# A change to a kernel

A Trainium2 kernel in raw Bass. Each change is traced through the code before it is run; then its result is given, and at the end why.

## The inputs

The reference program's inputs, by name, type and shape:

~~~text
x: float32 [128, 32, 512]
itok_B_78_3631: int32 [128]
itok_B_0_15: int32 [128]
itok_B_2_6: int32 [128]
L0_cond_log_dt: float32 [32]
L0_cond_C: float32 [32, 64, 2]
L0_cond_log_A_real: float32 [32, 64]
L0_cond_A_imag: float32 [32, 64]
L0_cond_D: float32 [32]
L1_cond_weights: float32 [16, 32, 32]
L2_cond_weights: float32 [16, 32, 32]
L3_cond_W_gate: float32 [1376, 512]
L3_cond_W_up: float32 [1376, 512]
L3_cond_W_down: float32 [512, 1376]
L3_cond_A_gate: float32 [1, 16, 16, 512]
L3_cond_B_gate: float32 [1, 16, 1376, 16]
L3_cond_A_up: float32 [1, 16, 16, 512]
L3_cond_B_up: float32 [1, 16, 1376, 16]
L3_cond_A_down: float32 [1, 16, 16, 1376]
L3_cond_B_down: float32 [1, 16, 512, 16]
~~~

## The kernel

This version passes the check below. Parts that the changes do not touch are left out, as marked.

~~~python
import math
from contextlib import ExitStack
import concourse.bass as bass
from concourse import mybir
ALU = mybir.AluOpType
ACT = mybir.ActivationFunctionType
F32 = mybir.dt.float32
F32R = mybir.dt.float32r
I32 = mybir.dt.int32
SP, ACTE = mybir.EngineType.SP, mybir.EngineType.Activation
B, C, T = 128, 32, 512
NS = 64
NCOND = 16
F = 1376
NA, RANK = 16, 16
P = 128
KT = T // P
FT = -(-F // P)
FTAIL = F - (FT - 1) * P
FP = FT * P
UI, UN = 32, T // 32
GB = P // C
NG = 2
BB = NG * GB
TB = BB * C
NBLK = B // BB
WGU = 2 * KT * FP
TN = GB * C
NT = B // GB
PAIRS = ((8, 11), (0, 4), (4, 8))
FW = {q: min(b * P, F) - a * P for q, (a, b) in enumerate(PAIRS)}
NAG = 2 * GB * RANK
KW = 2 * F + NAG
OFF_U = F + NAG
NAD = GB * RANK
DW = NAD + T + NAD
DH = (NAD + T) // 2
WA, WAD, WB, WBD = RANK * 2 * KT, RANK * FT, FT * 2 * P, T
WDJ = ((0, 4), (4, 8), (8, 11))
NW = 2 * KT + len(WDJ)
ROUND = 12582912.0
PIC = 3.1415925
# ... lines 43 to 46 left out
K_ID, K_BLK = 0, 128
K_N = 384
K_T, K_PU, K_PV, K_S = 0, 512, 528, 560
K_PN = 568
NTP = 4
NUW = 6
NWE, NUE = 6, 10
NW_KF, NW_T, NW_MLP = 4, 40, 30
UCOLS, VCOLS = C * UN, C * UI
X_SB = UCOLS
X_SBH = UCOLS + C
X_V = UCOLS + 2 * C
X_COS = X_V + VCOLS
X_CB = X_COS + UCOLS
X_N = X_CB + C
def cond_resid_kernel(nc, xT, x, lens, idx, ssm, dskip, cst, cstp, w1t, w2, wall, ta, tad, tb, tbd, out):
    kpad = nc.dram_tensor("kpad", (C, P + T), F32, kind="Internal").ap()
    x1p = nc.dram_tensor("x1p", (B * C, T), F32, kind="Internal").ap()
    tm_d = nc.dram_tensor("tm_d", (NCOND, C, 2, C), F32, kind="Internal").ap()
    x1p_bct = x1p.rearrange("(b c) t -> b c t", c=C)
    ctx = ExitStack()
    with ctx:
        def sem(name):
            return ctx.enter_context(nc.semaphore(name))
        def sbin(stack):
            return lambda name, shape, dt=F32: stack.enter_context(nc.sbuf_tensor(name, shape, dt))
        ps = ctx.enter_context(nc.psum_tensor("ps", [P, 8, 512], F32))
        gub = [ps[:, n, :] for n in range(4)]
        atp = ps[:, 4, :]
        misc = ps[:, 5, :]
        acc = [ps[:, 6 + n, 0:DH] for n in range(2)]
# ... lines 78 to 80 left out
        def split_buffers(name, shape):
            hi = sbin(ctx)(name + "_hi", shape, F32R)
            with ExitStack() as raw_only:
                raw = sbin(raw_only)(name + "_raw", shape)
            return hi, raw, sbin(ctx)(name + "_lo", shape, F32R)
        sb = sbin(ctx)
# ... lines 87 to 90 left out
        odd = sb("odd", [P, 1])
        mask4 = sb("mask4", [P, GB])
        wbd = sb("wbd", [P, 2, 2, P], F32R)
        wg_hi, wg_raw, wg_lo = split_buffers("wg", [P, KT, KW])
        with ExitStack() as early:
            ua = sbin(early)("ua", [P, NUW, 2, KT * B])
        wd_hi = sbin(ctx)("wd_hi", [P, FT, DW], F32R)
# ... lines 98 to 102 left out
        sb = sbin(ctx)
        mk = sb("mk", [P, T])
        prep = ExitStack()
        sb = sbin(prep)
        wms = sb("wms", [C, NCOND, 2, C])
        w1s = sb("w1s", [C, NCOND, C])
        w2s = sb("w2s", [C, NCOND, C])
        prep.close()
        sb = sbin(ctx)
        brs = [sb("braw0", [P, 4 * 2 * P])]
        bdraw = sb("bdraw", [P, T])
        mask = sb("mask", [P, GB * RANK])
        agraw = sb("agraw", [P, GB * WA])
        adraw = sb("adraw", [P, GB * WAD])
        x1_hi, xa, x1_lo = split_buffers("x1", [P, T])
        x1s = [x1_hi, x1_lo]
        xb = sb("xb", [P, T])
        prep = ExitStack()
        sb = sbin(prep)
        csp = sb("csp", [P, K_PN])
        pk = sb("pk", [P, 5, C])
# ... lines 124 to 129 left out
        zer = sb("zer", [C, P])
        kf = sb("kf", [UN, C, UI])
        prep.close()
        conv = ExitStack()
        sb = sbin(conv)
        tr = sb("tr", [P, NTP, 2, T])
        yo = sb("yo", [P, 2, 2, T])
        ux = sb("ux", [P, C // 2 - 2 * NUW, 2, KT * B])
        conv.close()
        sb = sbin(ctx)
        brs.append(sb("braw1", [P, 4 * 2 * P]))
        bst = sb("bst", [P, 2, 4 * 2 * P], F32R)
        bdst = sb("bdst", [P, T], F32R)
        x3n = sb("x3n", [P, 2, T])
        x3s = [sb("x3_hi", [P, KT, TN], F32R), sb("x3_lo", [P, KT, TN], F32R)]
        act_t = sb("act_t", [P, T])
        ats = [sb("at_hi", [P, T], F32R), sb("at_lo", [P, T], F32R)]
        tm = sb("tm", [P, 2, P])
        ts2 = [sb("t_hi", [P, 2, P], F32R), sb("t_lo", [P, 2, P], F32R)]
        tdm = sb("tdm", [P, P])
        tds = [sb("td_hi", [P, P], F32R), sb("td_lo", [P, P], F32R)]
        outb = sb("outb", [P, T])
        names = """pk cst cstp small lens w12 zer kf kout wm wms tst tt0 tt1 tt2 tt3 x0
            a1 da dch ph tg kuv kps whi wlo wlv y
            ev yst0 yst1 wz msk
            xin xsum x1hi x1lo wbd x3mm x3n x3t x3hi x3lo
# ... lines 156 to 159 left out
        def at(eng, value):
            return value if isinstance(value, int) else eng.snap(value)
        ident = cs[:, K_ID:K_ID + P]
        tvals = csp[:, K_T:K_T + T]
        def u_pair(q):
            return (ub[:, q] if q < NUW else ua[:, q - NUW] if q < 2 * NUW else ux[:, q - 2 * NUW])
        def load_toeplitz(eng, q):
            src = kpad[2 * q:2 * q + 2, 0:T]
            src = bass.AP(src.tensor, src.offset, [[1, P], [P + T, 2], [1, T]])
            eng.dma_start(tr[:, q % NTP], src).then_inc(s[f"tt{q % NTP}"], 16)
        def load_u(eng, q):
            eng.dma_start(u_pair(q), xT[2 * q:2 * q + 2].rearrange("c p w -> p c w")).then_inc(s[f"u{q}"], 16)
        def entries(engine, i, which, count, lo, hi):
            row = ixs[0:1, bass.ds((i * 2 + which) * BB + lo, hi - lo)]
            _, values = nc.values_load_multi_w_load_instructions(row, engines=(engine,), min_val=0, max_val=count - 1)
            return [bass.ds(v, 1) for v in values]
        pu = csp[:, K_PU:K_PU + UN]
        pv = csp[:, K_PV:K_PV + UI]
        def outer(eng, dst, col, powers, n):
            return eng.tensor_tensor(dst.rearrange("p (h n) -> p h n", n=n),
                                     sm[:, col, :].unsqueeze(2).to_broadcast([P, C, n]),
                                     powers.unsqueeze(1).to_broadcast([P, C, n]), ALU.mult)
        def w_part(gate_up, down, n):
            if n < 2 * KT:
                u, k = n // KT, n % KT
                return gate_up[:, k, u * OFF_U:u * OFF_U + F]
            j0, j1 = WDJ[n - 2 * KT]
            return down[:, j0:j1, NAD:NAD + T]
        def w_hbm(n):
            if n < 2 * KT:
                return wall[:, n * FP:n * FP + F]
            j0, j1 = WDJ[n - 2 * KT]
            return wall[:, WGU + j0 * T:WGU + j1 * T].rearrange("p (j t) -> p j t", t=T)
        def ad_slot(tile, p):
            o = (NAD + T) * p
            return tile[:, :, o:o + NAD]
        def ag_view(tile, u):
            o = F + u * NAD
            return tile[:, :, o:o + NAD].rearrange("p k (b r) -> p k b r", r=RANK)
        def ag_from(u):
            return agraw[:].rearrange("p (b r u k) -> p u k b r", b=GB, u=2, k=KT)[:, u]
        def ad_view(tile, p):
            return ad_slot(tile, p).rearrange("p j (b r) -> p j b r", r=RANK)
        def ad_from():
            return adraw[:].rearrange("p (b r j) -> p j b r", b=GB, j=FT)
        def b_view(p, q):
            n = PAIRS[q][1] - PAIRS[q][0]
            return bst[:, (p + q) % 2, 0:n * 2 * P].rearrange("p (u j f) -> p j u f", u=2, f=P)
        def b_from(p, q):
            n = PAIRS[q][1] - PAIRS[q][0]
            return brs[(p + q) % 2][:, 0:n * 2 * P].rearrange("p (j u f) -> p j u f", u=2, f=P)
        block = ctx.enter_context(nc.Block())
        @block.sync
        def _(sp):
            sp.dma_start(pk[:], ssm).then_inc(s["pk"], 16)
            sp.dma_start(csp[:], cstp).then_inc(s["cstp"], 16)
            sp.dma_start(cs[:], cst[:, 0:P]).then_inc(s["cst"], 16)
            sp.dma_start(w1s[:], w1t).then_inc(s["w12"], 16)
            sp.dma_start(w2s[:], w2).then_inc(s["w12"], 16)
            sp.dma_start(dsk[:], dskip).then_inc(s["small"], 16)
            sp.dma_start(leni[:], lens).then_inc(s["lens"], 16)
            sp.dma_start(ixs[:], idx).then_inc(s["small"], 16)
            def load_w(n):
                sp.dma_start(w_part(wg_raw, wd_raw, n), w_hbm(n)).then_inc(s[f"wl{n}"], 16)
            for n in range(NWE):
                load_w(n)
                load_u(sp, n)
            for q in range(NWE, NUE):
                load_u(sp, q)
            sp.wait_ge(s["wms"], 2)
            sp.dma_start(tm_d.rearrange("s c l d -> c s l d"), wms[:]).then_inc(s["tst"], 16)
            def load_wbd(t, e, p):
                if t is not None:
                    sp.wait_ge(s["x3mm"], t)
                for b in range(GB):
                    p0, p1 = b * C, (b + 1) * C
                    sp.dma_start(wbd[p0:p1, p, :, p0:p1].bitcast(F32), tm_d[e[b]].rearrange("a c l d -> (a c) l d")
                                 ).then_inc(s["wbd"], 16)
            def load_x(t):
                row = at(sp, t * TN)
                sp.wait_ge(s["x3mm"], t)
                sp.dma_start(xa[:], x1p[bass.ds(row, TN), :]).then_inc(s["xin"], 16)
                sp.dma_start(xb[:], x[bass.ds(row, TN), :]).then_inc(s["xin"], 16)
            def load_ag(t, e, first=False):
                if not first:
                    sp.wait_ge(s["aglo"], t)
                for b in range(GB):
                    sp.dma_start(agraw[:, b * WA:(b + 1) * WA], ta[e[b]].rearrange("a p w -> (a p) w")
                                 ).then_inc(s["ag"], 16)
            def load_ad(t, e, first=False):
                if not first:
                    sp.wait_ge(s["adlo"], t)
                for b in range(GB):
                    sp.dma_start(adraw[:, b * WAD:(b + 1) * WAD], tad[e[b]].rearrange("a p w -> (a p) w")
                                 ).then_inc(s["ad"], 16)
            def load_b(t, e, p, q, free=None):
                if free is not None:
                    sp.wait_ge(s["blo"], free)
                    sp.sem_inc(s["bfree"], 1)
                o, w = PAIRS[q][0] * 2 * P, (PAIRS[q][1] - PAIRS[q][0]) * 2 * P
                for b in range(GB):
                    rows = tb[e[b], :, o:o + w].rearrange("a k w -> (a k) w")
                    sp.dma_start(brs[(p + q) % 2][b * 2 * RANK:(b + 1) * 2 * RANK, 0:w],
                                 rows.unsqueeze(1).to_broadcast([RANK, 2, w])).then_inc(s[f"b{(p + q) % 2}"], 16)
            def load_bd(t, e, first=False):
                if not first:
                    sp.wait_ge(s["bdlo"], t)
                for b in range(GB):
                    rows = tbd[e[b]].rearrange("a k w -> (a k) w")
                    sp.dma_start(bdraw[b * 2 * RANK:(b + 1) * 2 * RANK, :],
                                 rows.unsqueeze(1).to_broadcast([RANK, 2, T])).then_inc(s["bd"], 16)
            def store_out(t):
                row = at(sp, t * TN)
                sp.wait_ge(s["evac"], t + 1)
                sp.dma_start(out[bass.ds(row, TN), :], outb[:]).then_inc(s["ost"], 16)
            def tile_io(t, p, here, there, mixes, first=False, last=False):
# ... lines 276 to 280 left out
                    load_ad(t + 1, there)
                    load_wbd(t if not first else None, mixes, 1 - p)
                    load_b(t + 1, there, 1 - p, 0, t * 3 + 2)
                if not first:
                    store_out(t - 1)
                if not last:
                    load_b(t + 1, there, 1 - p, 1, t * 3 + 3)
                    load_bd(t + 1, there)
            def block_io(i, first=False, last=False):
                here = entries(SP, i, 0, NA, 0, BB)
                there = None if last else entries(SP, i + 1, 0, NA, 0, GB)
                mixes = entries(SP, i, 1, NCOND, GB, BB)
                after = None if last else entries(SP, i + 1, 1, NCOND, 0, GB)
                if first:
                    load_b(0, here[0:GB], 0, 1)
                tile_io(i * 2, 0, here[0:GB], here[GB:], mixes, first=first)
                tile_io(i * 2 + 1, 1, here[GB:], there, after, last=last)
            sp.wait_ge(s["kout"], 32)
            for q in range(NTP):
                load_toeplitz(sp, q)
            sp.wait_ge(s["small"], 32)
            sp.wait_ge(s["wz"], 1)
            sp.wait_ge(s["tst"], 16)
            here = entries(SP, 0, 0, NA, 0, GB)
            mixes = entries(SP, 0, 1, NCOND, 0, GB)
            def alongside(q):
                if q < 2 * KT - NWE:
                    load_w(NWE + q)
                if 1 <= q <= C // 2 - NUE:
                    load_u(sp, NUE + q - 1)
                if q == NUW - 1:
                    for n in range(2 * KT, NW):
                        load_w(n)
                if q == NUW + 1:
                    load_wbd(None, mixes, 0)
                    sp.dma_start(xb[:], x[0:TN, :]).then_inc(s["x0"], 16)
                if q == NUW + 2:
                    load_ag(0, here, True)
                if q == NUW + 3:
                    load_b(0, here, 0, 0)
                if q == NUW + 4:
                    load_ad(0, here, True)
                if q == NUW + 5:
                    load_bd(0, here, True)
            def to_tile(c):
                sp.dma_start(xa[c:P:C, :], yo[0:GB, c // 2 % 2, c % 2, :]).then_inc(s["x0"], 16)
            def store_y(q):
                sp.dma_start(x1p_bct[:, 2 * q:2 * q + 2, :], yo[:, q % 2]).then_inc(s[f"yst{q % 2}"], 16)
            for q in range(C // 2 - 2):
                sp.wait_ge(s["ev"], 2 * q + 2)
                store_y(q)
                if q + NTP < C // 2:
                    load_toeplitz(sp, q + NTP)
                alongside(q)
            sp.wait_ge(s["ev"], C - 2)
            store_y(C // 2 - 2)
            to_tile(C - 4)
            to_tile(C - 3)
            sp.wait_ge(s["yst0"], 16 * (C // 4 - 1))
            sp.wait_ge(s["yst1"], 16 * (C // 4 - 1))
            for b in range(GB):
                sp.dma_start(xa[b * C:b * C + C - 4, :], x1p[b * C:b * C + C - 4, :]).then_inc(s["x0"], 16)
            sp.wait_ge(s["ev"], C - 1)
            to_tile(C - 2)
            sp.wait_ge(s["ev"], C)
            to_tile(C - 1)
            store_y(C // 2 - 1)
            sp.wait_ge(s["x0"], 16 * (5 + GB))
            sp.wait_ge(s["yst0"], 16 * C // 4)
            sp.wait_ge(s["yst1"], 16 * C // 4)
            block_io(0, first=True)
            with sp.Fori(1, NBLK - 1) as i:
# ... lines 353 to 357 left out
        def _(pool):
            nc.gpsimd.memset(zer[:], 0.0).then_inc(s["zer"], 1)
            nc.gpsimd.memset(wbd[:].bitcast(F32), 0.0).then_inc(s["wz"], 1)
            def w_low(n):
                pool.wait_ge(s["whi"], n + 1)
                nc.gpsimd.tensor_tensor(w_part(wg_lo, wd_lo, n), w_part(wg_raw, wd_raw, n),
                                        w_part(wg_hi, wd_hi, n).bitcast(F32), ALU.subtract).then_inc(s["wlo"], 1)
            pool.wait_ge(s["kf"], 1)
            for n in (0, 1, 2, 3, 4, 5, 8, 9, 10):
                w_low(n)
            sub = nc.gpsimd.tensor_tensor
            def x_sum(t):
                pool.wait_ge(s["xin"], t * 32)
                sub(xa[:], xa[:], xb[:], ALU.add).then_inc(s["xsum"], 1)
            def x1_low(t):
                pool.wait_ge(s["x1hi"], t + 1)
                sub(x1_lo[:], xa[:], x1_hi[:].bitcast(F32), ALU.subtract).then_inc(s["x1lo"], 1)
            def ag_low(t):
                pool.wait_ge(s["aghi"], t + 1)
                for u in range(2):
                    last = sub(ag_view(wg_lo, u), ag_from(u), ag_view(wg_hi, u).bitcast(F32), ALU.subtract)
                last.then_inc(s["aglo"], 1)
            def ad_low(t, p):
                pool.wait_ge(s["adhi"], t + 1)
                sub(ad_view(wd_lo, p), ad_from(), ad_view(wd_hi, p).bitcast(F32), ALU.subtract).then_inc(s["adlo"], 1)
            def b_low(t, p, q):
                pool.wait_ge(s["bhi"], t * 3 + q + 1)
                v = b_view(p, q)
                sub(v, b_from(p, q), v.bitcast(F32), ALU.subtract).then_inc(s["blo"], 1)
            def bd_low(t):
                pool.wait_ge(s["bdhi"], t + 1)
                sub(bdst[:], bdraw[:], bdst[:].bitcast(F32), ALU.subtract).then_inc(s["bdlo"], 1)
            ag_low(0)
            ad_low(0, 0)
            b_low(0, 0, 0)
            def tile_lows(t, p, last=False):
                if not last:
                    x_sum(t + 1)
                b_low(t, p, 1)
                if not last:
                    ag_low(t + 1)
                    x1_low(t + 1)
                b_low(t, p, 2)
                bd_low(t)
                if not last:
                    ad_low(t + 1, 1 - p)
                    b_low(t + 1, 1 - p, 0)
            with pool.Fori(0, NBLK - 1) as i:
                tile_lows(i * 2, 0)
                tile_lows(i * 2 + 1, 1)
            tile_lows(NT - 2, 0)
            tile_lows(NT - 1, 1, last=True)
        @block.scalar
        def _(act):
            def w_high(chunks):
                for n in chunks:
                    act.wait_ge(s[f"wl{n}"], 16)
                    nc.scalar.activation(w_part(wg_hi, wd_hi, n), w_part(wg_raw, wd_raw, n), ACT.Copy
                                         ).then_inc(s["whi"], 1)
# ... lines 417 to 419 left out
            nc.scalar.activation(sm[:, 4, :], sm[:, 2, :], ACT.Tanh, scale=0.5).then_inc(s["a1"], 1)
            act.wait_ge(s["cstp"], 16)
            for h in range(C):
                last = nc.scalar.activation(ex[:, h, :], csp[:, K_PU:K_PU + UN + UI], ACT.Exp, scale=sm[:, 2, h:h + 1])
# ... lines 424 to 428 left out
            nc.scalar.activation(xs[:, X_V:X_COS], xs[:, X_V:X_COS], ACT.Sin, bias=csp[:, K_S + 3:K_S + 4]
                                 ).then_inc(s["tg"], 1)
            act.wait_ge(s["wm"], 1)
            wm3 = wmp.rearrange("c (s d) -> c s d", d=C)
            nc.scalar.activation(wms[:, :, 0, :].bitcast(F32R), wm3, ACT.Copy).then_inc(s["wms"], 1)
            w_high(range(1, NWE))
            act.wait_ge(s["kf"], 1)
            act.dma_start(kpad[:, P - 1:P - 1 + T].rearrange("h (i j) -> i h j", j=UI), kf[:]).then_inc(s["kout"], 16)
            w_high(range(NWE, 2 * KT))
            act.wait_ge(s["y"], 4 * NUW)
            w_high(range(8, NW))
            copy = nc.scalar.activation
            def x1_high(t):
                act.wait_ge(s["xsum"], t + 1)
                copy(x1_hi[:], xa[:], ACT.Copy).then_inc(s["x1hi"], 1)
            def x3_copy(t, p):
                act.wait_ge(s["x3mm"], t + 1)
                copy(x3n[:, p, :], misc, ACT.Copy).then_inc(s["x3n"], 1)
            def x3_high(t):
                act.wait_ge(s["x3t"], t + 1)
                copy(x3s[0][:].rearrange("p k n -> p (k n)"), misc, ACT.Copy).then_inc(s["x3hi"], 1)
            def ag_high(t, first=False):
                act.wait_ge(s["ag"], (t + 1) * 16 * GB)
                if not first:
                    act.wait_ge(s["la"], t)
                for u in range(2):
                    last = copy(ag_view(wg_hi, u), ag_from(u), ACT.Copy)
                last.then_inc(s["aghi"], 1)
            def ad_high(t, p, free=None):
                act.wait_ge(s["ad"], (t + 1) * 16 * GB)
                if free is not None:
                    act.wait_ge(s["td"], free)
                copy(ad_view(wd_hi, p), ad_from(), ACT.Copy).then_inc(s["adhi"], 1)
            def b_high(t, p, q, free=None):
                slot = (p + q) % 2
                act.wait_ge(s[f"b{slot}"], (t * 3 + q - slot) * 8 * GB + 16 * GB)
                if free is not None:
                    act.wait_ge(s["gu"], free)
                copy(b_view(p, q), b_from(p, q), ACT.Copy, scale=odd[:, 0:1]).then_inc(s["bhi"], 1)
            def bd_high(t, first=False):
                act.wait_ge(s["bd"], (t + 1) * 16 * GB)
                if not first:
                    act.wait_ge(s["accd"], t)
                copy(bdst[:], bdraw[:], ACT.Copy, scale=odd[:, 0:1]).then_inc(s["bdhi"], 1)
            def silu(t, p, q):
                w = FW[q]
                act.wait_ge(s["gu"], t * 3 + q + 1)
                copy(act_t[:, 0:w], gub[2 * ((p + q) % 2)][:, 0:w], ACT.Silu).then_inc(s["silu"], 1)
            def a_high(t, q):
                n = PAIRS[q][1] - PAIRS[q][0]
                act.wait_ge(s["att"], t * 3 + q + 1)
                copy(ats[0][:, 0:n * P], atp[:, 0:n * P], ACT.Copy).then_inc(s["ahi"], 1)
            def t_high(t):
                act.wait_ge(s["tmt"], t + 1)
                copy(ts2[0][:].rearrange("p u n -> p (u n)"), misc[:, 0:2 * P], ACT.Copy).then_inc(s["thi2"], 1)
            def td_high(t):
                act.wait_ge(s["tdt"], t + 1)
                copy(tds[0][:], misc[:, 0:P], ACT.Copy).then_inc(s["tdhi"], 1)
            ag_high(0, True)
            ad_high(0, 0)
            x1_high(0)
            act.wait_ge(s["y"], C)
            act.wait_ge(s["yst0"], 16 * C // 4)
            act.wait_ge(s["yst1"], 16 * C // 4)
            x3_copy(0, 0)
            x3_high(0)
            act.wait_ge(s["msk"], 1)
            b_high(0, 0, 0)
            def tile_act(t, p, first=False, last=False):
                if not first:
                    silu(t - 1, 1 - p, 2)
                    a_high(t - 1, 2)
                t_high(t)
                b_high(t, p, 1, None if first else t * 3)
                silu(t, p, 0)
                if not first:
                    td_high(t - 1)
                a_high(t, 0)
                if not last:
                    ag_high(t + 1)
                    x1_high(t + 1)
                b_high(t, p, 2, t * 3 + 1)
                silu(t, p, 1)
                bd_high(t, first)
                a_high(t, 1)
                if not last:
                    x3_copy(t + 1, 1 - p)
                    ad_high(t + 1, 1 - p, None if first else t)
                    b_high(t + 1, 1 - p, 0, t * 3 + 2)
                    x3_high(t + 1)
# ... lines 519 to 529 left out
        def _(dve):
            chain = [0]
            def link(ins):
                chain[0] += 1
                ins.then_inc(s["dch"], 1)
                dve.wait_ge(s["dch"], chain[0])
            V = nc.vector
            def w_low(n):
                dve.wait_ge(s["whi"], n + 1)
                V.tensor_tensor(w_part(wg_lo, wd_lo, n), w_part(wg_raw, wd_raw, n),
                                w_part(wg_hi, wd_hi, n).bitcast(F32), ALU.subtract).then_inc(s["wlv"], 1)
            def v(n):
                return sm[:, n, :]
            DT, EA, A_, BI, TH = 0, 1, 2, 3, 4
# ... lines 544 to 589 left out
            def pair(n):
                return sm[:, n:n + 2, :]
            def twice(a):
                return a.unsqueeze(1).to_broadcast([P, 2, C])
# ... lines 594 to 620 left out
            link(V.scalar_tensor_tensor(out=v(QQ), in0=v(TI), scalar=sre, in1=v(T2), op0=ALU.mult, op1=ALU.add))
            dve.wait_ge(s["a1"], 2)
            dve.wait_ge(s["tg"], 2)
            V.tensor_tensor(xs[:, X_V:X_COS].rearrange("p (h n) -> p h n", n=UI),
                            xs[:, X_V:X_COS].rearrange("p (h n) -> p h n", n=UI), ex[:, :, UN:UN + UI], ALU.mult)
# ... lines 626 to 630 left out
                                 v(PP).unsqueeze(2).to_broadcast([P, C, UN]), ALU.mult))
            link(V.tensor_tensor(kk[:, 0:UCOLS], kk[:, UCOLS:2 * UCOLS], kk[:, 0:UCOLS], ALU.subtract))
            V.tensor_tensor(us3, us3, ex[:, :, 0:UN], ALU.mult).then_inc(s["kuv"], 1)
            dve.wait_ge(s["wms"], 1)
            V.tensor_tensor(wms[:, :, 1, :].bitcast(F32R), wmp.rearrange("c (s d) -> c s d", d=C),
                            wms[:, :, 0, :], ALU.subtract).then_inc(s["wms"], 1)
            for n in range(2):
                dve.wait_ge(s["kps"], n + 1)
                last = V.tensor_scalar(kf[:].rearrange("i h j -> i (h j)")[:, n * 512:(n + 1) * 512], kp[n], 2.0,
                                       None, ALU.mult)
            link(last)
            dve.wait_ge(s["small"], 32)
            d0 = kf[0:1, :, 0:1].rearrange("i h j -> i (h j)")
            V.tensor_tensor(d0, d0, dsk[:], ALU.add).then_inc(s["kf"], 1)
            link(V.tensor_scalar(atp[:, 2 * P:3 * P], ident, 0.0, None, ALU.mult))
            link(V.tensor_reduce(odd[:], ident.rearrange("p (n e) -> p n e", e=2)[:, :, 1:2], mybir.AxisListType.XY, ALU.add))
            link(V.tensor_reduce(mask4[:], ident.rearrange("p (b e) -> p b e", b=GB), mybir.AxisListType.X, ALU.add))
            V.tensor_scalar(mask[:].rearrange("p (b r) -> p b r", b=GB), mask4[:].unsqueeze(2).to_broadcast([P, GB, RANK]),
                            0.5, None, ALU.mult).then_inc(s["msk"], 1)
            dve.wait_ge(s["msk"], 1)
            for h in range(C):
                q = h // 2
                if h in (10, 12):
                    w_low(NWE + (h - 10) // 2)
                dve.wait_ge(s["y"], h + 1)
                if q >= 2:
                    dve.wait_ge(s[f"yst{q % 2}"], 16 * (q // 2))
                V.tensor_tensor(yo[:, q % 2, h % 2, :], yp[h % 4], mk[:], ALU.mult).then_inc(s["ev"], 1)
            tt = V.tensor_tensor
            def x3_low(t):
                dve.wait_ge(s["x3hi"], t + 1)
                tt(x3s[1][:].rearrange("p k n -> p (k n)"), misc, x3s[0][:].rearrange("p k n -> p (k n)").bitcast(F32),
                   ALU.subtract).then_inc(s["x3lo"], 1)
            def t_mask(t, p):
                dve.wait_ge(s["la"], t + 1)
                dup = [2, NAD, 2]
                tt(tm[:].rearrange("p u (n e) -> p u n e", e=2),
                   gub[2 * (p % 2)][:, FW[0]:FW[0] + NAG].rearrange("p (u n) -> p u n", u=2).unsqueeze(3).to_broadcast([P] + dup),
                   mask[:].unsqueeze(1).unsqueeze(3).to_broadcast([P] + dup), ALU.mult).then_inc(s["tm"], 1)
            def t_low(t):
                dve.wait_ge(s["thi2"], t + 1)
                tt(ts2[1][:].rearrange("p u n -> p (u n)"), misc[:, 0:2 * P],
                   ts2[0][:].rearrange("p u n -> p (u n)").bitcast(F32), ALU.subtract).then_inc(s["tlo2"], 1)
            def act_mul(t, p, q):
                w = FW[q]
                dve.wait_ge(s["silu"], t * 3 + q + 1)
                tt(act_t[:, 0:w], act_t[:, 0:w], gub[2 * ((p + q) % 2) + 1][:, 0:w], ALU.mult).then_inc(s["mul"], 1)
            def a_low(t, q):
                n = PAIRS[q][1] - PAIRS[q][0]
                dve.wait_ge(s["ahi"], t * 3 + q + 1)
                tt(ats[1][:, 0:n * P], atp[:, 0:n * P], ats[0][:, 0:n * P].bitcast(F32), ALU.subtract
                   ).then_inc(s["alo"], 1)
            def td_mask(t, p):
                dve.wait_ge(s["td"], t + 1)
                cols = acc[0][:, 0:NAD] if p == 0 else acc[1][:, DH - NAD:DH]
                dup = [NAD, 2]
                tt(tdm[:].rearrange("p (n e) -> p n e", e=2), cols.unsqueeze(2).to_broadcast([P] + dup),
                   mask[:].unsqueeze(2).to_broadcast([P] + dup), ALU.mult).then_inc(s["tdm"], 1)
            def td_low(t):
                dve.wait_ge(s["tdhi"], t + 1)
                tt(tds[1][:], misc[:, 0:P], tds[0][:].bitcast(F32), ALU.subtract).then_inc(s["tdlo"], 1)
            def out_sum(t, p, stored=None):
                dve.wait_ge(s["accd"], t + 1)
                if stored is not None:
                    dve.wait_ge(s["ost"], stored)
                cut = DH - NAD if p == 0 else DH
                left = acc[0][:, NAD:DH] if p == 0 else acc[0]
                right = acc[1] if p == 0 else acc[1][:, 0:DH - NAD]
                tt(outb[:, 0:cut], left, x3n[:, p, 0:cut], ALU.add)
                tt(outb[:, cut:T], right, x3n[:, p, cut:T], ALU.add).then_inc(s["evac"], 1)
            dve.wait_ge(s["x0"], 16 * (5 + GB))
            tt(xa[:], xa[:], xb[:], ALU.add).then_inc(s["xsum"], 1)
            dve.wait_ge(s["x1hi"], 1)
            tt(x1_lo[:], xa[:], x1_hi[:].bitcast(F32), ALU.subtract).then_inc(s["x1lo"], 1)
            x3_low(0)
            def tile_dve(t, p, first=False, second=False, last=False):
                if not first:
                    act_mul(t - 1, 1 - p, 2)
                t_mask(t, p)
                if not first:
                    a_low(t - 1, 2)
                t_low(t)
                if not first:
                    td_mask(t - 1, 1 - p)
                act_mul(t, p, 0)
                if not first:
                    td_low(t - 1)
                a_low(t, 0)
                if not first:
                    out_sum(t - 1, 1 - p, None if second else (t - 1) * 16)
                act_mul(t, p, 1)
                a_low(t, 1)
                if not last:
                    x3_low(t + 1)
# ... lines 725 to 737 left out
        def _(pe):
# ... lines 739 to 742 left out
            for c in range(NCOND):
# ... lines 744 to 747 left out
                last = mm(o, idc, idc, start=False, stop=True)
            last.then_inc(s["wm"], 1)
            pe.wait_ge(s["kuv"], 1)
            for h in range(C):
# ... lines 752 to 756 left out
            PASSES = ((0, 0), (0, 1), (1, 0))
            def keep_warm(bank, n):
                for _ in range(n):
                    mm(bank[:, 0:2 * P], wg_hi[:, 0, 0:P], wg_hi[:, 0, 0:2 * P], start=True, stop=True)
            pe.wait_ge(s["whi"], 1)
            pe.wait_ge(s["wms"], 2)
            keep_warm(misc, NW_KF)
            pe.wait_ge(s["kf"], 1)
            keep_warm(misc, NW_T)
            for h in range(C):
                q = h // 2
                if h % 2 == 0:
                    pe.wait_ge(s[f"u{q}"], 16)
                    pe.wait_ge(s[f"tt{q % NTP}"], 16 * (q // NTP) + 16)
                if h >= 4:
                    pe.wait_ge(s["ev"], h - 3)
                for c in range(KT):
                    last = mm(yp[h % 4][:, c * P:T], u_pair(q)[:, h % 2, c * P:(c + 1) * P],
# ... lines 775 to 777 left out
            wds = [wd_hi, wd_lo]
            def mix(t, p):
                pe.wait_ge(s["x1hi"], t + 1)
                pe.wait_ge(s["wbd"], (t + 1) * 16 * GB)
                mm(misc, wbd[:, p, 0, :], x1_hi[:], start=True, stop=False)
                mm(misc, wbd[:, p, 1, :], x1_hi[:], start=False, stop=False)
                pe.wait_ge(s["x1lo"], t + 1)
                mm(misc, wbd[:, p, 0, :], x1_lo[:], start=False, stop=True).then_inc(s["x3mm"], 1)
            def x3_turn(t, p):
                pe.wait_ge(s["x3n"], t + 1)
                for k in range(KT):
                    last = nc.tensor.transpose(misc[:, k * P:(k + 1) * P], x3n[:, p, k * P:(k + 1) * P], ident)
                last.then_inc(s["x3t"], 1)
            def chunk(p, q, u):
                bank = gub[2 * ((p + q) % 2) + u]
                w = FW[q]
                o = u * OFF_U + PAIRS[q][0] * P
                n = w + NAG if (q == 0 and u == 0) else w
                for k in range(KT):
                    for a, b in PASSES:
                        last = mm(bank[:, 0:n], x3s[a][:, k, :], wgs[b][:, k, o:o + n],
                                  start=(k == 0 and a + b == 0), stop=False, skip_group_check=True)
                return last
            def lora_b(t, p, q):
                pe.wait_ge(s["blo"], t * 3 + q + 1)
                w = FW[q]
                n = (PAIRS[q][1] - PAIRS[q][0]) * P
                for u in range(2):
                    for a in range(2):
                        last = mm(gub[2 * ((p + q) % 2) + u][:, 0:w], ts2[a][:, u, :],
                                  bst[:, (p + q) % 2, u * n:u * n + w], start=False, stop=(a == 1),
                                  skip_group_check=True)
                last.then_inc(s["gu"], 1)
            def t_turn(t):
                pe.wait_ge(s["tm"], t + 1)
                for u in range(2):
                    last = nc.tensor.transpose(misc[:, u * P:(u + 1) * P], tm[:, u, :], ident)
                last.then_inc(s["tmt"], 1)
            def td_turn(t):
                pe.wait_ge(s["tdm"], t + 1)
                nc.tensor.transpose(misc[:, 0:P], tdm[:], ident).then_inc(s["tdt"], 1)
            def a_turn(t, q):
                pe.wait_ge(s["mul"], t * 3 + q + 1)
                j0, j1 = PAIRS[q]
                for j in range(j0, j1):
                    m = P if j < FT - 1 else FTAIL
                    o = (j - j0) * P
                    last = nc.tensor.transpose(atp[0:m, o:o + P], act_t[:, o:o + m], ident)
                last.then_inc(s["att"], 1)
            def down(t, p, q):
                pe.wait_ge(s["alo"], t * 3 + q + 1)
                j0, j1 = PAIRS[q]
                for j in range(j0, j1):
                    m = P if j < FT - 1 else FTAIL
                    for a, b in PASSES:
                        for h in range(2):
                            o = NAD * p + h * DH
                            last = mm(acc[h], ats[a][0:m, (j - j0) * P:(j - j0 + 1) * P], wds[b][0:m, j, o:o + DH],
                                      start=(q == 0 and j == j0 and a + b == 0), stop=False, skip_group_check=True)
                if q == 2:
                    last.then_inc(s["td"], 1)
            def lora_b_down(t, p):
                pe.wait_ge(s["tdlo"], t + 1)
                pe.wait_ge(s["bdlo"], t + 1)
                cut = DH - NAD if p == 0 else DH
                left = acc[0][:, NAD:DH] if p == 0 else acc[0]
                right = acc[1] if p == 0 else acc[1][:, 0:DH - NAD]
                for a in range(2):
                    mm(left, tds[a][:], bdst[:, 0:cut], start=False, stop=(a == 1), skip_group_check=True)
                    last = mm(right, tds[a][:], bdst[:, cut:T], start=False, stop=(a == 1), skip_group_check=True)
                last.then_inc(s["accd"], 1)
            keep_warm(atp, NW_MLP)
            mix(0, 0)
            keep_warm(atp, 4)
            x3_turn(0, 0)
            keep_warm(atp, 10)
            pe.wait_ge(s["ev"], C)
            pe.wait_ge(s["wlo"], 6)
            pe.wait_ge(s["wlv"], 2)
            def tile_pe(t, p, first=False, last=False):
                pe.wait_ge(s["x3lo"], t + 1)
                pe.wait_ge(s["aglo"], t + 1)
                chunk(p, 0, 0).then_inc(s["la"], 1)
                if not first:
                    a_turn(t - 1, 2)
                chunk(p, 0, 1)
                t_turn(t)
                if not first:
                    down(t - 1, 1 - p, 2)
                pe.wait_ge(s["tlo2"], t + 1)
                lora_b(t, p, 0)
                chunk(p, 1, 0)
                if not first:
                    td_turn(t - 1)
                a_turn(t, 0)
                chunk(p, 1, 1)
                if not first:
                    lora_b_down(t - 1, 1 - p)
                lora_b(t, p, 1)
                chunk(p, 2, 0)
                if not first:
                    pe.wait_ge(s["evac"], t)
                else:
                    pe.wait_ge(s["wlo"], 9)
                pe.wait_ge(s["adlo"], t + 1)
                down(t, p, 0)
                a_turn(t, 1)
                if not last:
                    mix(t + 1, 1 - p)
                chunk(p, 2, 1)
                lora_b(t, p, 2)
                if not last:
                    x3_turn(t + 1, 1 - p)
                down(t, p, 1)
# ... lines 892 to 902 left out
def kernel(**inputs):
# ... lines 904 to 910 left out
    def twice(a):
        return np.concatenate([a.T, a.T], axis=0)
    ssm = np.stack([np.broadcast_to(g["L0_cond_log_dt"], (P, C)), twice(g["L0_cond_log_A_real"]),
                    twice(g["L0_cond_A_imag"]), twice(g["L0_cond_C"][..., 0]), twice(g["L0_cond_C"][..., 1])], axis=1)
    cst = np.zeros((P, K_N), np.float32)
    cst[:, K_ID:K_ID + P] = np.eye(P)
    cst[:, K_BLK:K_BLK + TB] = 0.5 * np.kron(np.eye(BB), np.ones((RANK, C)))
    cstp = np.zeros((P, K_PN), np.float32)
# ... lines 919 to 928 left out
    def hidden(w):
        o = np.zeros((P, KT, FP), np.float32)
        o[:, :, :F] = w.T.reshape(KT, P, F).transpose(1, 0, 2)
        return o.reshape(P, KT * FP)
# ... lines 933 to 956 left out
    for name, a in arrays.items():
        a = np.ascontiguousarray(a)
        feeds["in_" + name] = a
        args.append(nc.dram_tensor("in_" + name, a.shape, mb.dt.from_np(a.dtype), kind="ExternalInput").ap())
    args.append(nc.dram_tensor("out_x", (B * C, T), mb.dt.from_np(np.dtype("float32")), kind="ExternalOutput").ap())
# ... lines 962 to 965 left out
~~~

## The check

Each version is built for the chip and then run in the instruction-level simulator with its race detector on. The run must end, and the outputs must be finite and agree with the reference within bounds. A version can fail by a data race, a semaphore race, a deadlock, NaN or inf, wrong values, a read of memory that it has not written, or a refusal by the build. The simulator fills memory that was never written with NaN and refuses most reads of bytes that still belong to an earlier tile.

## Change 1, to the kernel above

~~~diff
--- before.py
+++ after.py
@@ -51,7 +51,8 @@
 NTP = 4
 NUW = 6
 NWE, NUE = 6, 10
-NW_KF, NW_T, NW_MLP = 4, 40, 30
+NCX, CT = 2, 24
+NW_KF, NW_T = 4, 40
 UCOLS, VCOLS = C * UN, C * UI
 X_SB = UCOLS
 X_SBH = UCOLS + C
@@ -63,6 +64,7 @@
     kpad = nc.dram_tensor("kpad", (C, P + T), F32, kind="Internal").ap()
     x1p = nc.dram_tensor("x1p", (B * C, T), F32, kind="Internal").ap()
     tm_d = nc.dram_tensor("tm_d", (NCOND, C, 2, C), F32, kind="Internal").ap()
+    tm_f = nc.dram_tensor("tm_f", (NCOND, C, C), F32, kind="Internal").ap()
     x1p_bct = x1p.rearrange("(b c) t -> b c t", c=C)
     ctx = ExitStack()
     with ctx:
@@ -91,6 +93,7 @@
         odd = sb("odd", [P, 1])
         mask4 = sb("mask4", [P, GB])
         wbd = sb("wbd", [P, 2, 2, P], F32R)
+        wx = sb("wx", [GB, NCX, P])
         wg_hi, wg_raw, wg_lo = split_buffers("wg", [P, KT, KW])
         with ExitStack() as early:
             ua = sbin(early)("ua", [P, NUW, 2, KT * B])
@@ -105,12 +108,12 @@
         prep = ExitStack()
         sb = sbin(prep)
         wms = sb("wms", [C, NCOND, 2, C])
+        wmf = sb("wmf", [C, NCOND, C])
         w1s = sb("w1s", [C, NCOND, C])
         w2s = sb("w2s", [C, NCOND, C])
         prep.close()
         sb = sbin(ctx)
         brs = [sb("braw0", [P, 4 * 2 * P])]
-        bdraw = sb("bdraw", [P, T])
         mask = sb("mask", [P, GB * RANK])
         agraw = sb("agraw", [P, GB * WA])
         adraw = sb("adraw", [P, GB * WAD])
@@ -137,19 +140,20 @@
         ux = sb("ux", [P, C // 2 - 2 * NUW, 2, KT * B])
         conv.close()
         sb = sbin(ctx)
-        brs.append(sb("braw1", [P, 4 * 2 * P]))
-        bst = sb("bst", [P, 2, 4 * 2 * P], F32R)
-        bdst = sb("bdst", [P, T], F32R)
         x3n = sb("x3n", [P, 2, T])
         x3s = [sb("x3_hi", [P, KT, TN], F32R), sb("x3_lo", [P, KT, TN], F32R)]
+        brs.append(sb("braw1", [P, 4 * 2 * P]))
         act_t = sb("act_t", [P, T])
+        bdst = sb("bdst", [P, T], F32R)
+        bdraw = sb("bdraw", [P, T])
+        bst = sb("bst", [P, 2, 4 * 2 * P], F32R)
         ats = [sb("at_hi", [P, T], F32R), sb("at_lo", [P, T], F32R)]
         tm = sb("tm", [P, 2, P])
         ts2 = [sb("t_hi", [P, 2, P], F32R), sb("t_lo", [P, 2, P], F32R)]
         tdm = sb("tdm", [P, P])
         tds = [sb("td_hi", [P, P], F32R), sb("td_lo", [P, P], F32R)]
         outb = sb("outb", [P, T])
-        names = """pk cst cstp small lens w12 zer kf kout wm wms tst tt0 tt1 tt2 tt3 x0
+        names = """pk cst cstp small lens w12 zer kf kout wm wms tst tt0 tt1 tt2 tt3 x0 xt wx x3h
             a1 da dch ph tg kuv kps whi wlo wlv y
             ev yst0 yst1 wz msk
             xin xsum x1hi x1lo wbd x3mm x3n x3t x3hi x3lo
@@ -179,6 +183,8 @@
             return eng.tensor_tensor(dst.rearrange("p (h n) -> p h n", n=n),
                                      sm[:, col, :].unsqueeze(2).to_broadcast([P, C, n]),
                                      powers.unsqueeze(1).to_broadcast([P, C, n]), ALU.mult)
+        def x3_part(n, h):
+            return x3s[n][:, 2 * h:2 * h + 2, :].rearrange("p k n -> p (k n)")
         def w_part(gate_up, down, n):
             if n < 2 * KT:
                 u, k = n // KT, n % KT
@@ -226,8 +232,9 @@
                 load_u(sp, n)
             for q in range(NWE, NUE):
                 load_u(sp, q)
-            sp.wait_ge(s["wms"], 2)
+            sp.wait_ge(s["wms"], 3)
             sp.dma_start(tm_d.rearrange("s c l d -> c s l d"), wms[:]).then_inc(s["tst"], 16)
+            sp.dma_start(tm_f.rearrange("s c d -> c s d"), wmf[:]).then_inc(s["tst"], 16)
             def load_wbd(t, e, p):
                 if t is not None:
                     sp.wait_ge(s["x3mm"], t)
@@ -281,7 +288,9 @@
                     load_ad(t + 1, there)
                     load_wbd(t if not first else None, mixes, 1 - p)
                     load_b(t + 1, there, 1 - p, 0, t * 3 + 2)
-                if not first:
+                if first:
+                    load_bd(0, here, True)
+                else:
                     store_out(t - 1)
                 if not last:
                     load_b(t + 1, there, 1 - p, 1, t * 3 + 3)
@@ -299,8 +308,8 @@
             for q in range(NTP):
                 load_toeplitz(sp, q)
             sp.wait_ge(s["small"], 32)
-            sp.wait_ge(s["wz"], 1)
-            sp.wait_ge(s["tst"], 16)
+            sp.wait_ge(s["wz"], 3)
+            sp.wait_ge(s["tst"], 32)
             here = entries(SP, 0, 0, NA, 0, GB)
             mixes = entries(SP, 0, 1, NCOND, 0, GB)
             def alongside(q):
@@ -314,38 +323,35 @@
                 if q == NUW + 1:
                     load_wbd(None, mixes, 0)
                     sp.dma_start(xb[:], x[0:TN, :]).then_inc(s["x0"], 16)
+                if q == NUW + 6:
+                    for b in range(GB):
+                        sp.dma_start(wx[b:b + 1, :, b * C:(b + 1) * C], tm_f[mixes[b], C - NCX:C, :]).then_inc(s["wx"], 16)
                 if q == NUW + 2:
                     load_ag(0, here, True)
                 if q == NUW + 3:
                     load_b(0, here, 0, 0)
                 if q == NUW + 4:
                     load_ad(0, here, True)
-                if q == NUW + 5:
-                    load_bd(0, here, True)
             def to_tile(c):
-                sp.dma_start(xa[c:P:C, :], yo[0:GB, c // 2 % 2, c % 2, :]).then_inc(s["x0"], 16)
+                sp.dma_start(xa[c:P:C, :], yo[0:GB, c // 2 % 2, c % 2, :]).then_inc(s["xt"], 16)
             def store_y(q):
                 sp.dma_start(x1p_bct[:, 2 * q:2 * q + 2, :], yo[:, q % 2]).then_inc(s[f"yst{q % 2}"], 16)
-            for q in range(C // 2 - 2):
+            for q in range(C // 2):
                 sp.wait_ge(s["ev"], 2 * q + 2)
+                if CT <= 2 * q < C - NCX:
+                    to_tile(2 * q)
+                    to_tile(2 * q + 1)
                 store_y(q)
                 if q + NTP < C // 2:
                     load_toeplitz(sp, q + NTP)
                 alongside(q)
-            sp.wait_ge(s["ev"], C - 2)
-            store_y(C // 2 - 2)
-            to_tile(C - 4)
-            to_tile(C - 3)
-            sp.wait_ge(s["yst0"], 16 * (C // 4 - 1))
-            sp.wait_ge(s["yst1"], 16 * (C // 4 - 1))
-            for b in range(GB):
-                sp.dma_start(xa[b * C:b * C + C - 4, :], x1p[b * C:b * C + C - 4, :]).then_inc(s["x0"], 16)
-            sp.wait_ge(s["ev"], C - 1)
-            to_tile(C - 2)
-            sp.wait_ge(s["ev"], C)
-            to_tile(C - 1)
-            store_y(C // 2 - 1)
-            sp.wait_ge(s["x0"], 16 * (5 + GB))
+                if 2 * q == CT + 2:
+                    sp.wait_ge(s["yst0"], 16 * (CT // 4))
+                    sp.wait_ge(s["yst1"], 16 * (CT // 4))
+                    for b in range(GB):
+                        sp.dma_start(xa[b * C:b * C + CT, :], x1p[b * C:b * C + CT, :]).then_inc(s["x0"], 16)
+            sp.wait_ge(s["x0"], 16 * (1 + GB))
+            sp.wait_ge(s["xt"], 16 * (C - NCX - CT))
             sp.wait_ge(s["yst0"], 16 * C // 4)
             sp.wait_ge(s["yst1"], 16 * C // 4)
             block_io(0, first=True)
@@ -358,6 +364,8 @@
         def _(pool):
             nc.gpsimd.memset(zer[:], 0.0).then_inc(s["zer"], 1)
             nc.gpsimd.memset(wbd[:].bitcast(F32), 0.0).then_inc(s["wz"], 1)
+            nc.gpsimd.memset(wx[:], 0.0).then_inc(s["wz"], 1)
+            nc.gpsimd.memset(xa[:], 0.0).then_inc(s["wz"], 1)
             def w_low(n):
                 pool.wait_ge(s["whi"], n + 1)
                 nc.gpsimd.tensor_tensor(w_part(wg_lo, wd_lo, n), w_part(wg_raw, wd_raw, n),
@@ -431,6 +439,7 @@
             act.wait_ge(s["wm"], 1)
             wm3 = wmp.rearrange("c (s d) -> c s d", d=C)
             nc.scalar.activation(wms[:, :, 0, :].bitcast(F32R), wm3, ACT.Copy).then_inc(s["wms"], 1)
+            nc.scalar.activation(wmf[:], wm3, ACT.Copy).then_inc(s["wms"], 1)
             w_high(range(1, NWE))
             act.wait_ge(s["kf"], 1)
             act.dma_start(kpad[:, P - 1:P - 1 + T].rearrange("h (i j) -> i h j", j=UI), kf[:]).then_inc(s["kout"], 16)
@@ -488,11 +497,13 @@
             ad_high(0, 0)
             x1_high(0)
             act.wait_ge(s["y"], C)
+            x3_copy(0, 0)
+            act.wait_ge(s["x3t"], 1)
+            for h in range(2):
+                copy(x3_part(0, h), misc[:, h * 2 * P:(h + 1) * 2 * P], ACT.Copy).then_inc(s["x3hi" if h else "x3h"], 1)
+            act.wait_ge(s["msk"], 1)
             act.wait_ge(s["yst0"], 16 * C // 4)
             act.wait_ge(s["yst1"], 16 * C // 4)
-            x3_copy(0, 0)
-            x3_high(0)
-            act.wait_ge(s["msk"], 1)
             b_high(0, 0, 0)
             def tile_act(t, p, first=False, last=False):
                 if not first:
@@ -631,7 +642,7 @@
                                  v(PP).unsqueeze(2).to_broadcast([P, C, UN]), ALU.mult))
             link(V.tensor_tensor(kk[:, 0:UCOLS], kk[:, UCOLS:2 * UCOLS], kk[:, 0:UCOLS], ALU.subtract))
             V.tensor_tensor(us3, us3, ex[:, :, 0:UN], ALU.mult).then_inc(s["kuv"], 1)
-            dve.wait_ge(s["wms"], 1)
+            dve.wait_ge(s["wms"], 2)
             V.tensor_tensor(wms[:, :, 1, :].bitcast(F32R), wmp.rearrange("c (s d) -> c s d", d=C),
                             wms[:, :, 0, :], ALU.subtract).then_inc(s["wms"], 1)
             for n in range(2):
@@ -645,6 +656,7 @@
             link(V.tensor_scalar(atp[:, 2 * P:3 * P], ident, 0.0, None, ALU.mult))
             link(V.tensor_reduce(odd[:], ident.rearrange("p (n e) -> p n e", e=2)[:, :, 1:2], mybir.AxisListType.XY, ALU.add))
             link(V.tensor_reduce(mask4[:], ident.rearrange("p (b e) -> p b e", b=GB), mybir.AxisListType.X, ALU.add))
+            dve.wait_ge(s["tst"], 32)
             V.tensor_scalar(mask[:].rearrange("p (b r) -> p b r", b=GB), mask4[:].unsqueeze(2).to_broadcast([P, GB, RANK]),
                             0.5, None, ALU.mult).then_inc(s["msk"], 1)
             dve.wait_ge(s["msk"], 1)
@@ -655,6 +667,12 @@
                 dve.wait_ge(s["y"], h + 1)
                 if q >= 2:
                     dve.wait_ge(s[f"yst{q % 2}"], 16 * (q // 2))
+                if h >= CT + 4:
+                    dve.wait_ge(s["xt"], 16 * (2 * q - 2 - CT))
+                if h == C - 1:
+                    dve.wait_ge(s["x0"], 16 * (1 + GB))
+                    dve.wait_ge(s["xt"], 16 * (C - NCX - CT))
+                    V.tensor_tensor(xa[:], xa[:], xb[:], ALU.add).then_inc(s["xsum"], 1)
                 V.tensor_tensor(yo[:, q % 2, h % 2, :], yp[h % 4], mk[:], ALU.mult).then_inc(s["ev"], 1)
             tt = V.tensor_tensor
             def x3_low(t):
@@ -698,11 +716,12 @@
                 right = acc[1] if p == 0 else acc[1][:, 0:DH - NAD]
                 tt(outb[:, 0:cut], left, x3n[:, p, 0:cut], ALU.add)
                 tt(outb[:, cut:T], right, x3n[:, p, cut:T], ALU.add).then_inc(s["evac"], 1)
-            dve.wait_ge(s["x0"], 16 * (5 + GB))
-            tt(xa[:], xa[:], xb[:], ALU.add).then_inc(s["xsum"], 1)
             dve.wait_ge(s["x1hi"], 1)
             tt(x1_lo[:], xa[:], x1_hi[:].bitcast(F32), ALU.subtract).then_inc(s["x1lo"], 1)
-            x3_low(0)
+            for h in range(2):
+                dve.wait_ge(s["x3hi" if h else "x3h"], 1)
+                tt(x3_part(1, h), misc[:, h * 2 * P:(h + 1) * 2 * P], x3_part(0, h).bitcast(F32), ALU.subtract
+                   ).then_inc(s["x3lo" if h else "x3h"], 1)
             def tile_dve(t, p, first=False, second=False, last=False):
                 if not first:
                     act_mul(t - 1, 1 - p, 2)
@@ -759,7 +778,7 @@
                 for _ in range(n):
                     mm(bank[:, 0:2 * P], wg_hi[:, 0, 0:P], wg_hi[:, 0, 0:2 * P], start=True, stop=True)
             pe.wait_ge(s["whi"], 1)
-            pe.wait_ge(s["wms"], 2)
+            pe.wait_ge(s["wms"], 3)
             keep_warm(misc, NW_KF)
             pe.wait_ge(s["kf"], 1)
             keep_warm(misc, NW_T)
@@ -788,12 +807,12 @@
                 for k in range(KT):
                     last = nc.tensor.transpose(misc[:, k * P:(k + 1) * P], x3n[:, p, k * P:(k + 1) * P], ident)
                 last.then_inc(s["x3t"], 1)
-            def chunk(p, q, u):
+            def chunk(p, q, u, ks=range(KT)):
                 bank = gub[2 * ((p + q) % 2) + u]
                 w = FW[q]
                 o = u * OFF_U + PAIRS[q][0] * P
                 n = w + NAG if (q == 0 and u == 0) else w
-                for k in range(KT):
+                for k in ks:
                     for a, b in PASSES:
                         last = mm(bank[:, 0:n], x3s[a][:, k, :], wgs[b][:, k, o:o + n],
                                   start=(k == 0 and a + b == 0), stop=False, skip_group_check=True)
@@ -846,18 +865,36 @@
                     mm(left, tds[a][:], bdst[:, 0:cut], start=False, stop=(a == 1), skip_group_check=True)
                     last = mm(right, tds[a][:], bdst[:, cut:T], start=False, stop=(a == 1), skip_group_check=True)
                 last.then_inc(s["accd"], 1)
-            keep_warm(atp, NW_MLP)
-            mix(0, 0)
+            pe.wait_ge(s["x1hi"], 1)
+            pe.wait_ge(s["wbd"], 16 * GB)
+            pe.wait_ge(s["wx"], 16 * GB)
+            for l in range(2):
+                mm(misc, wbd[:, 0, l, :], x1_hi[:], start=(l == 0), stop=False, skip_group_check=True)
+            def mix_late(n):
+                q = C // 2 - 1
+                pe.wait_ge(s["ev"], C - NCX + n + 1)
+                return mm(misc, wx[:, n, :], yo[0:GB, q % 2, n, :], start=False, stop=False, skip_group_check=True)
+            mix_late(0)
+            pe.wait_ge(s["x1lo"], 1)
+            mm(misc, wbd[:, 0, 0, :], x1_lo[:], start=False, stop=False, skip_group_check=True)
+            mix_late(1).then_inc(s["x3mm"], 1)
             keep_warm(atp, 4)
             x3_turn(0, 0)
-            keep_warm(atp, 10)
+            keep_warm(atp, 6)
             pe.wait_ge(s["ev"], C)
             pe.wait_ge(s["wlo"], 6)
             pe.wait_ge(s["wlv"], 2)
             def tile_pe(t, p, first=False, last=False):
-                pe.wait_ge(s["x3lo"], t + 1)
-                pe.wait_ge(s["aglo"], t + 1)
-                chunk(p, 0, 0).then_inc(s["la"], 1)
+                if first:
+                    pe.wait_ge(s["x3h"], 2)
+                    pe.wait_ge(s["aglo"], 1)
+                    chunk(p, 0, 0, range(KT // 2))
+                    pe.wait_ge(s["x3lo"], 1)
+                    chunk(p, 0, 0, range(KT // 2, KT)).then_inc(s["la"], 1)
+                else:
+                    pe.wait_ge(s["x3lo"], t + 1)
+                    pe.wait_ge(s["aglo"], t + 1)
+                    chunk(p, 0, 0).then_inc(s["la"], 1)
                 if not first:
                     a_turn(t - 1, 2)
                 chunk(p, 0, 1)
~~~

### Trace

1. Hunks in order.
- Constants: `NCX, CT = 2, 24`; `NW_MLP` goes.
- DRAM `tm_f` is added.
- SBUF: `wx` [4, 2, 128] and `wmf` are added; `bdraw` moves behind the conv stack; the buffers over `tr`, `yo` and `ux` are reordered.
- Semaphores `xt`, `wx`, `x3h` are added; the helper `x3_part` is added.
- SP: `wms` wait 3, a second `tst` DMA, `load_bd(0)` moved into `tile_io`, `wz` 3, `tst` 32, `wx` loads at q = 12, `to_tile` on `xt`, one store loop with q = 0..15, `xa` rows loaded at q = 13.
- Pool: memsets of `wx` and `xa`.
- ACT: writes `wmf`; `x3_copy(0,0)` and two half copies precede the `yst` waits.
- DVE: `wms` 2, `tst` 32 before `mask`, `xt` waits, the `xa` sum at h = 31, two half subtractions.
- PE: `wms` 3, `chunk` takes `ks`, the first mix is split with `mix_late`, the first chunk is split.

2. Space. `wx` adds 1024 B and moving `bdraw` takes 2048 B out of the base. The conv stack is 16384 + 8192 + 16384 = 40960 B. The buffers over it now total 35328 + 2048 = 37376 B, so conv stays the peak and the total falls.

3. First overlay, from the start of `wms`. Prep: `wms` 0–4096, `wmf` –6144, `w1s` –8192, `w2s` –10240. Over it: `braw0` 0–4096, `mask` –4352, `agraw` –6400, `adraw` –9216, `x1_hi` –11264, `xa` –13312. Does the early `xa` memset hit `w2s`? No, `xa` starts at 11264. `mask` overwrites `wmf`, and `dve.wait_ge(s["tst"], 32)` covers both DMAs that read prep data. `agraw` and `adraw` loads follow SP's `tst` 32, reached only after `wms` 3 and hence after `wm`.

4. Second overlay. `tr` slots: 0 = `x3n`, 1 = `x3_hi` and `x3_lo`, 2 = `braw1`, 3 = `act_t` and `bdst`. `yo` at 16384–24576 lies under `bdraw` and most of `bst`. ACT writes `x3n` after `act.wait_ge(s["y"], C)`, so PE has finished with `tr`. `braw1` is loaded after SP has seen `ev` 32. `b_high(0,0,0)` writes `bst[0]`, 18432–22528, after both `yst` waits; PE's reads of `yo` end before `x3mm` 1, which `x3_copy` awaits. The overlay is ordered.

5. `load_bd(0, here, True)` in the first `tile_io` comes after `load_b(..., t * 3 + 2)`, which waits `blo` 2. Could that close a cycle? `blo` 2 needs `b_high(0,0,1)`, which precedes `bd_high(0)` on ACT. `load_bd(1)` waits `bdlo` 1, after `load_bd(0)`. There is no cycle in the printed lines; `tile_io` is partly left out.

6. Late channels. `xa` rows 30 and 31 of each batch stay zero, so `x1_hi` there carries only `x`. `wx[b, n, b*C + d]` holds row 30+n of the mix of batch b, and `mix_late(n)` multiplies by `yo[0:GB, 1, n, :]`, q = 15. Rows 4 by 128 against 4 by 512 give 128 by 512 in one bank. The missing terms are added once. The zero columns of `wx` come from the memset, ordered by `wz` 3. The float32 operands resemble those of the conv matmuls.

7. `yst` at q = 13: the wait is 16 * (24 // 4) = 96 on each parity, with stores 12 and 13 already issued. Can store 12 fill in for store 10? DVE waited `yst0` 96 before h = 24, hence before `ev` 26 and store 12. Store 13 is gated likewise by `yst1` 96 at h = 26. Both totals were reached before the next store on that semaphore, so this wait is sound.

8. `xt` runs over both parities. SP: after `ev` 26 it issues `to_tile(24)` and `to_tile(25)`; after `ev` 28, `to_tile(26)` and `to_tile(27)`; after `ev` 30, 28 and 29. DVE at h = 28, q = 14, waits 16 * (28 - 2 - 24) = 32, meaning 24 and 25 have finished reading `yo` slot 0. Can 26 and 27 be in flight then? `ev` 28 is raised by h = 27, which precedes the wait at h = 28. Between the two pairs SP performs `store_y(12)`, the `wx` loads and `wait_ge(s["ev"], 28)`; none waits on `xt`. Four DMAs can therefore be counting on `xt` when DVE asks for 32.

9. Does the queue order them? The Trainium skill's DMA page says completion is not first-in first-out per issuing engine, and that with two DMAs in flight on one semaphore a later DMA's increments can fill the count of the earlier. DVE's wait on `yst0` 112 proves store 12 complete, but `to_tile(24)` is a separate DMA, counted on `xt`. So 32 can be met from 26 and 27. The same recurs at h = 30: the wait is 64, and 28 and 29 may be out after `ev` 30. Only the wait for 96 at h = 31 covers every DMA on `xt`. This is a finding: a wait that different increments can meet.

10. `x3h` halves. ACT copies `misc[:, 0:256]`, raises `x3h`, then at once copies `misc[:, 256:512]`. DVE on `x3h` 1 reads `misc[:, 0:256]`. Both reads are of bank 5 across all quadrants, and nothing orders DVE's first read with ACT's second. The Trainium skill's PSUM page counts read against read on one bank and quadrant as a collision, even at disjoint columns. It is a second hazard, later in time; whether the simulator reports two reads is not shown. The counts themselves close: ACT raises `x3h` to 1, DVE to 2, and PE waits 2.

11. Remaining deadlock check. DVE at h = 31 waits `x0` 80 (`xb` 16 plus four loads, 64), issued by SP at q = 7 and 13, and `xt` 96, issued by q = 14 after `ev` 30. PE's conv at h = 31 needs only `ev` 28. `x1_high(0)` on ACT needs `xsum`, which precedes `ev` 32. Nothing circles.

12. Weighing. Arithmetic, space and overlays hold. The `xt` wait at h = 28 is met first, and its ambiguity follows from the program order rather than from rare timing; the bank 5 reads come later. A semaphore race on `xt` is the expected first failure, with a PSUM bank conflict as the alternative.

Verdict before the run: it fails with a semaphore race (chance of passing: 24 in 100).

### Result

The version failed with a semaphore race.

~~~text
SemaphoreRace: DVE (I-2501) waits for semaphore $117 s_xt >= 32, which can be met by SP (I-298) (incremented it to 16), SP (I-299) (incremented it to 32) and also by SP (I-330) (incremented it to 48), SP (I-331) (incremented it to 64): on hardware the wait may pass after either.
~~~

## Trying a fix

Step 9 found it: DVE's wait for `s_xt >= 32` at h = 28 means `to_tile(24)` and `to_tile(25)`, I-298 and I-299, but 26 and 27, I-330 and I-331, also count. One semaphore per `yo` slot separates them; h = 30's wait needs it too.

~~~diff
--- before.py
+++ after.py
@@ -154,5 +154,5 @@
         tds = [sb("td_hi", [P, P], F32R), sb("td_lo", [P, P], F32R)]
         outb = sb("outb", [P, T])
-        names = """pk cst cstp small lens w12 zer kf kout wm wms tst tt0 tt1 tt2 tt3 x0 xt wx x3h
+        names = """pk cst cstp small lens w12 zer kf kout wm wms tst tt0 tt1 tt2 tt3 x0 xt0 xt1 wx x3h
             a1 da dch ph tg kuv kps whi wlo wlv y
             ev yst0 yst1 wz msk
@@ -334,5 +334,5 @@
                     load_ad(0, here, True)
             def to_tile(c):
-                sp.dma_start(xa[c:P:C, :], yo[0:GB, c // 2 % 2, c % 2, :]).then_inc(s["xt"], 16)
+                sp.dma_start(xa[c:P:C, :], yo[0:GB, c // 2 % 2, c % 2, :]).then_inc(s[f"xt{c // 2 % 2}"], 16)
             def store_y(q):
                 sp.dma_start(x1p_bct[:, 2 * q:2 * q + 2, :], yo[:, q % 2]).then_inc(s[f"yst{q % 2}"], 16)
@@ -352,5 +352,6 @@
                         sp.dma_start(xa[b * C:b * C + CT, :], x1p[b * C:b * C + CT, :]).then_inc(s["x0"], 16)
             sp.wait_ge(s["x0"], 16 * (1 + GB))
-            sp.wait_ge(s["xt"], 16 * (C - NCX - CT))
+            for n in range(2):
+                sp.wait_ge(s[f"xt{n}"], 32 * (((C - NCX - CT) // 2 + 1 - n) // 2))
             sp.wait_ge(s["yst0"], 16 * C // 4)
             sp.wait_ge(s["yst1"], 16 * C // 4)
@@ -669,8 +670,9 @@
                     dve.wait_ge(s[f"yst{q % 2}"], 16 * (q // 2))
                 if h >= CT + 4:
-                    dve.wait_ge(s["xt"], 16 * (2 * q - 2 - CT))
+                    dve.wait_ge(s[f"xt{q % 2}"], 32 * ((q - CT // 2) // 2))
                 if h == C - 1:
                     dve.wait_ge(s["x0"], 16 * (1 + GB))
-                    dve.wait_ge(s["xt"], 16 * (C - NCX - CT))
+                    for n in range(2):
+                        dve.wait_ge(s[f"xt{n}"], 32 * (((C - NCX - CT) // 2 + 1 - n) // 2))
                     V.tensor_tensor(xa[:], xa[:], xb[:], ALU.add).then_inc(s["xsum"], 1)
                 V.tensor_tensor(yo[:, q % 2, h % 2, :], yp[h % 4], mk[:], ALU.mult).then_inc(s["ev"], 1)
~~~

At h = 28 only channels 24 and 25 can make `xt0` 32; 28 and 29 are issued after `ev` 30, behind that wait. `xt1` counts only 26 and 27. The totals are 64 and 32. One semaphore is added and no SBUF. The bank 5 reads of step 10 remain, as does the risk of a later fault hidden by this one in the reordered overlays or the float32 late matmuls; the other printed waits count out, so a pass is likelier. Chance of passing: 77 in 100.

The patched version failed with a data race.

~~~text
PsumBankConflict: PSUM bank conflict (core 0): DVE READ(ps) and the earlier Activation READ(ps) both use PSUM bank 5, partitions 0-31, and nothing orders them: the earlier instruction is Activation instruction #58 and engine DVE is only synchronized with Activation instructions through #57. Two engines may not access one 2048-byte PSUM bank within the same 32-partition quadrant at the same time, reads included and whether or not their bytes overlap (here partitions 0-127 on Activation and 0-127 on DVE): the bank is one single-ported RAM per partition and the hardware does not arbitrate. On trn2 the NEFF runs to completion and NRT reports TRAINIUM_NC_ERROR_TYPE_PSUM_COLLISION (NRT_EXEC_COMPLETED_WITH_ERR, code 1004), a colliding read can return corrupted data and a colliding Activation or DVE write is mostly dropped; measured for every pairing of a PE write, an Activation read or write and a DVE read or write in one block, clean across quadrants and across banks. Order the two with a semaphore wait, or put them on different banks. (neuron-cc's scheduler fences such pairs, in a pass co
~~~

### A second try, on top of the first

The `xt` race is gone; a fault it hid, the one step 10 named, now shows. The message has the earlier Activation #58 and a later DVE read of bank 5 unordered, with DVE synchronized only through #57; its end is cut. `misc` is bank 5. ACT's first half copy raises `x3h` to 1, likely #57, and the copy of `misc[:, 256:512]` follows without a wait, likely #58, while DVE subtracts from `misc[:, 0:256]` after `x3h` 1. The change's split brought this in: `x3_low` used to wait for the whole copy. The repair must keep the two reads apart. DVE already raises `x3h` to 2 after its subtraction, so ACT's second copy can wait for that. Delaying DVE until `x3hi` 1 would also do, but would put ACT's second copy before the half that PE awaits.

~~~diff
--- before.py
+++ after.py
@@ -502,4 +502,6 @@
             act.wait_ge(s["x3t"], 1)
             for h in range(2):
+                if h:
+                    act.wait_ge(s["x3h"], 2)
                 copy(x3_part(0, h), misc[:, h * 2 * P:(h + 1) * 2 * P], ACT.Copy).then_inc(s["x3hi" if h else "x3h"], 1)
             act.wait_ge(s["msk"], 1)
~~~

The four reads of bank 5 now alternate: ACT, DVE on `x3h` 1, ACT on `x3h` 2, DVE on `x3hi` 1. DVE's first half needs nothing later from ACT, so no cycle forms, and PE's wait for 2 is unchanged. PE's next write to `misc` waits for `tm`, after both subtractions. What remains is a later fault in the moved `bdraw` load or the values of the split mix; the counts and overlays there appear sound. Chance of passing: 86 in 100.

The patched version passed the check.

The run after the first try shows the `xt` race gone. The last shows the bank 5 pair ordered and the moved load, overlays and split mix acceptable to the check; the split of h = 30's wait was not run alone. It was not run on a chip. The patch cures both faults. It gives up the overlap of ACT's second half copy with DVE's first half subtraction and keeps the rest of the change. The check reports no other fault.

## Why change 1 failed

The rule stands in the first message and on the Trainium skill's DMA page: DMAs in flight on one semaphore can fill each other's count. Before the change the `to_tile` copies counted on `x0`, which was awaited only at its full total, and no later channel overwrote the `yo` slots that they read.

The second rule stands in the second message and on the skill's PSUM page: two engines may not use one bank and quadrant at once, reads included. Before the change DVE's `x3_low(0)` waited for ACT's single copy of `misc`.

A chip is exposed too, to the bank 5 reads. By the DMA page a four-partition HWDGE copy uses k = 4, so 12 of 16 arrive at issue; four copies give 48 before data need move, so a count of 32 does not by itself show `to_tile(24)` complete (not run).

The trace in hindsight. Steps 8 and 9 decided the first failure, with the right counts: 32 at h = 28, 64 at h = 30. Step 9 is false in "Only the wait for 96 at h = 31 covers every DMA on `xt`": SP also waits 16 * (32 - 2 - 24) = 96 before `block_io(0, first=True)`. Step 10 holds and named the second fault; it left open whether the simulator reports two reads of bank 5, and the run after the first try shows that it does. Step 12 put the two in the right order. Step 5 rested partly on the left-out part of `tile_io`. That the patched version passes leaves no fatal fault for the check in the space, overlays and late-channel sums.

To carry over. When a change puts several DMAs on one semaphore and waits for a partial count, check whether a later DMA on it can be issued before that wait has passed, with its increments not ordered after those that the wait counts; here a semaphore per `yo` slot, with the next use gated behind the wait, removes the ambiguity. When it splits a PSUM copy into halves for two engines, order their accesses to the same bank and quadrant as well, or put the halves in different banks.
